# A change to a kernel

A Trainium2 kernel in raw Bass. Each change is traced through the code before it is run; then its result is given, and at the end why.

## The inputs

The reference program's inputs, by name, type and shape:

~~~text
x: float32 [8, 256, 160]
ctx_768: float32 [8, 512, 96]
L0_xattn_Wq: float32 [160, 160]
L0_xattn_Wk: float32 [96, 160]
L0_xattn_Wv: float32 [96, 160]
L0_xattn_Wq_ca: float32 [4, 160]
L0_xattn_Wk_ca: float32 [96, 160]
L0_xattn_Wv_ca: float32 [96, 160]
L0_xattn_Wout: float32 [160, 160]
L0_xattn_b_out: float32 [160]
L1_xattn_g1: float32 [160]
L1_xattn_be1: float32 [160]
L1_xattn_wq1: float32 [160, 1280]
L1_xattn_wk1: float32 [160, 1280]
L1_xattn_wv1: float32 [160, 1280]
L1_xattn_wo1: float32 [1280, 160]
L1_xattn_bo1: float32 [160]
L1_xattn_g2: float32 [160]
L1_xattn_be2: float32 [160]
L1_xattn_wq2: float32 [160, 1280]
L1_xattn_wk2: float32 [96, 1280]
L1_xattn_wv2: float32 [96, 1280]
L1_xattn_wo2: float32 [1280, 160]
L1_xattn_bo2: float32 [160]
L1_xattn_g3: float32 [160]
L1_xattn_be3: float32 [160]
L1_xattn_w_ff1: float32 [160, 1280]
L1_xattn_b_ff1: float32 [1280]
L1_xattn_w_ff2: float32 [640, 160]
L1_xattn_b_ff2: float32 [160]
~~~

## The kernel

This version passes the check below. Parts that the changes do not touch are left out, as marked.

~~~python
import math
from contextlib import ExitStack
import numpy as np
import concourse.bass as bass
from concourse import mybir
F32 = mybir.dt.float32
F32R = mybir.dt.float32r
BF16 = mybir.dt.bfloat16
F16 = mybir.dt.float16
ACT = mybir.ActivationFunctionType
ALU = mybir.AluOpType
AX = mybir.AxisListType
P = 128
NB, SEQ, HID = 8, 256, 160
QT = SEQ // P
# ... lines 16 to 18 left out
CTX, CDIM = 512, 96
HEADS, DH = 20, 64
# ... lines 21 to 25 left out
DV = DH + 1
# ... lines 27 to 30 left out
class Ring:
    BANKS = 3
    BEFORE = {"first": (), "steady": ("first", "steady"), "last": ("steady",), "tail": ("last",)}
    def __init__(self, units, periods=NB, apart=()):
        self.periods, self.apart = periods, apart
        self.keys = {kind: units(kind) for kind in ("first", "steady", "last", "tail")}
    def count(self, kind, period, pos, which=None):
# ... lines 38 to 50 left out
    def read(self, kind, period, key):
        return self.count(kind, period, self.keys[kind].index(key) + 1, False)
# ... lines 53 to 60 left out
        for before in self.BEFORE[kind]:
# ... lines 62 to 80 left out
def load_stacked(engine, out, w, semaphore):
    engine.dma_start(out, w[HA:HID, :][None, :, :].to_broadcast([REP, HB, w.shape[1]])).then_inc(semaphore, 16)
VECTORS = 5
def load_vectors(engine, g, be, bo, gain, shift, bo_row, semaphore):
# ... lines 85 to 88 left out
    engine.dma_start(bo_row[:, :], bo.rearrange("(a n) -> a n", a=1).to_broadcast([P, HID])).then_inc(semaphore, 16)
class SelfWeights:
# ... lines 91 to 106 left out
    def allocate_raw(self, stack):
        raw = stack.enter_context(self.nc.sbuf_tensor("sw_raw", [P, 2 * INNER], F32))
# ... lines 109 to 128 left out
        rows = slice(0, P) if part == "a" else slice(P // 2, P)
        high, low, stacked = (t[:, :] for t in {"q": self.q, "k": self.k, "v": self.v}[w])
        return (raw, high, low, rows) if part == "a" else (raw, stacked, stacked, rows)
    def high(self, engine, n):
        w, part = self.PIECES[n]
        engine.wait_ge(self.loaded["ab".index(part)], ("qkvo".index(w) + 1) * 16)
        raw, high, _, _ = self.operands(n)
# ... lines 136 to 138 left out
        raw, high, low, rows = self.operands(n)
        self.nc.gpsimd.tensor_tensor(low[rows], raw[rows], high[rows], ALU.subtract).then_inc(self.split, 1)
        engine.wait_ge(self.split, n + 1)
class CrossWeights:
# ... lines 143 to 157 left out
    def allocate_raw(self, stack):
        self.raw = [stack.enter_context(self.nc.sbuf_tensor(f"cw_raw{i}", [P, INNER], F32)) for i in range(2)]
# ... lines 160 to 169 left out
        rows = (slice(0, P), slice(0, P), slice(0, CDIM), slice(0, CDIM))[n]
# ... lines 171 to 180 left out
class LateRaw:
    def __init__(self, nc, stack, dram):
        self.dram = dram
        raw = stack.enter_context(nc.sbuf_tensor("lr_raw", [P, 4 * DFF], F32, side="right"))
# ... lines 185 to 204 left out
def attention(nc, name, cross, x, ident, ctx_dram, weights, background):
    KT = CTX // P if cross else SEQ // P
    KD = KT * P
    ROUNDS = KT // 2
    RB = ROUNDS * PAIRS
    MAX, MT, SCORE, WEIGH = 2, 3, 4, 5
    KEPT = 4
# ... lines 212 to 236 left out
    def items(kind, s):
        cur, more = kind != "tail", extras(kind, s)
        last = ROUNDS - 1
        out = []
        if (s >= MT and cur) or (s < MT and kind != "first"):
            out.append((0, ("mt", s)))
        out += [(0, key) for key in more[:2] if cross]
        weigh = (s >= WEIGH and cur) or (s < WEIGH and kind != "first")
        if cross:
            out += [(0, ("weigh", group)) for group in (0, 1) if weigh]
        if cur:
            out.append((last, ("proj", s)))
            if cross:
                out.append((last, ("kproj", s)))
        out += [(last, key) for key in (more[2:] if cross else more)]
        out += [(last, ("weigh", group)) for group in ((2, 3) if cross else range(4)) if weigh]
        return out
# ... lines 254 to 263 left out
        key = ("kproj" if cross else "proj", (s - MAX) % PAIRS)
# ... lines 265 to 272 left out
    with stack:
# ... lines 274 to 277 left out
        def sem(what):
            return stack.enter_context(nc.semaphore(f"{name}_{what}"))
# ... lines 280 to 304 left out
        maxima = sb("maxima", [P, 2, QT, 2, DH], F32)
# ... lines 306 to 309 left out
        recip = sb("recip", [P, 4], F32)
        attn = sb("attn", [P, QT, KEPT, P], F32)
# ... lines 312 to 314 left out
        max_bank = bank("max", 2)
        score_bank = bank("score", 2)
        pv_bank = bank("pv")
# ... lines 318 to 325 left out
        emptied = sem("emptied")
# ... lines 327 to 335 left out
        qk_hi = sem("qk_hi")
        max_filled = sem("max_filled")
        max_read = sem("max_read")
# ... lines 339 to 341 left out
        pv_done = sem("pv_done")
        recip_ready = sem("recip_ready")
        attn_ready = sem("attn_ready")
# ... lines 345 to 349 left out
        def _(sp):
# ... lines 351 to 365 left out
        def _(pool):
            def inverse_root(b):
                pool.wait_ge(var_ready, b + 1)
                nc.gpsimd.tensor_tensor(var_eps[:, :], mean_var[:, :, 1], eps[:, :], ALU.add).then_inc(var_eps_ready, 1)
# ... lines 370 to 376 left out
            def slot(kind, s, cur, prev, nxt):
                if s == 2 and nxt is not None:
                    inverse_root(nxt[0])
                if s == 4 and prev is not None:
                    rows = x[:, bass.ds(prev[0] * QT, QT), :]
                    nc.gpsimd.tensor_tensor(rows, rows, bo_row[:, None, :].to_broadcast([P, QT, HID]), ALU.add).then_inc(x_bo_ready, 1)
# ... lines 383 to 406 left out
        def _(act):
# ... lines 408 to 413 left out
            def extra(kind, period, key, batch):
                b, parity = batch
                what, _, i = key
                if what == "ln":
                    ln_transposed(kind, period, key, b)
                    return
                if what == "out":
                    return
                act.wait_ge(filled, ring.number(kind, period, key) + 1)
                bank_ = shared[ring.bank(kind, key)]
                if what == "ctx":
                    nc.scalar.copy(ctx_h[parity][:, :], bank_[0:CDIM, :]).then_inc(ctx_hi, 1)
                elif what == "v":
                    t, n = VU[i]
                    at, width = VN[n]
                    nc.scalar.copy(v_h[parity][:, t, at // DH:(at + width) // DH, 0:DH],
                                   bank_[:, 0:width].rearrange("p (h d) -> p h d", d=DH)).then_inc(v_hi, 1)
                elif what == "ot":
                    nc.scalar.copy(attn_th[:, 2 * i:2 * i + 2, :],
                                   bank_[:, :].rearrange("p (k q) -> p k q", k=2)).then_inc(attn_hi, 1)
            def projected(kind, s, cur, key):
# ... lines 435 to 438 left out
                nc.scalar.copy(qk_h[:, kept(parity, s), at:at + width], shared[ring.bank(kind, key)][:, 0:width]).then_inc(qk_hi, 1)
# ... lines 440 to 465 left out
        def _(dve):
# ... lines 467 to 474 left out
            def normalise(b):
                dve.wait_ge(rstd_ready, b + 1)
                for t in range(QT):
                    row = x[:, b * QT + t, :]
                    nc.vector.tensor_scalar(xn[:, t, 0, :], row[:, 0:HA], mean_var[:, t, 0:1], rstd[:, t:t + 1],
                                            ALU.subtract, ALU.mult)
                    ins = nc.vector.tensor_scalar(xn[:, t, 1, :].rearrange("p (r f) -> p r f", r=REP),
                                                  row[:, None, HA:HID].to_broadcast([P, REP, HB]),
                                                  mean_var[:, t, 0:1], rstd[:, t:t + 1], ALU.subtract, ALU.mult)
                ins.then_inc(xn_ready, 1)
            def extra(kind, period, key, batch):
                b, parity = batch
                what, _, i = key
                bank_ = shared[ring.bank(kind, key)]
                if what == "ln":
                    h, low = ln_h[parity], ln_l[parity]
                    dve.wait_ge(lnt_ready, b + 1)
                    nc.vector.tensor_copy(h[:, :, :], ln_t[:, :, :]).then_inc(emptied, 1)
                    dve.wait_ge(emptied, ring.read(kind, period, key))
                    nc.vector.tensor_tensor(low[:, :], ln_t[:, 0, :], h[:, 0, :], ALU.subtract)
                    nc.vector.tensor_tensor(h[HB:2 * HB, 1, :], ln_t[HB:2 * HB, 1, :], h[HB:2 * HB, 1, :], ALU.subtract)
                    nc.vector.tensor_tensor(h[3 * HB:P, 1, :], ln_t[3 * HB:P, 1, :], h[3 * HB:P, 1, :],
                                            ALU.subtract).then_inc(ln_ready, 1)
                elif what == "ctx":
                    dve.wait_ge(ctx_hi, b + 1)
                    nc.vector.tensor_tensor(ctx_l[parity][:, :], bank_[0:CDIM, :], ctx_h[parity][:, :],
                                            ALU.subtract).then_inc(emptied, 1)
                elif what == "v":
                    t, n = VU[i]
                    at, width = VN[n]
                    heads = slice(at // DH, (at + width) // DH)
                    dve.wait_ge(v_hi, b * len(VU) + i + 1)
                    nc.vector.tensor_tensor(v_l[parity][:, t, heads, :],
                                            bank_[:, 0:width].rearrange("p (h d) -> p h d", d=DH),
                                            v_h[parity][:, t, heads, 0:DH], ALU.subtract).then_inc(emptied, 1)
                elif what == "ot":
                    dve.wait_ge(attn_hi, b * (NCH // 2) + i + 1)
                    nc.vector.tensor_tensor(attn_tl[:, 2 * i:2 * i + 2, :],
                                            bank_[:, :].rearrange("p (k q) -> p k q", k=2),
                                            attn_th[:, 2 * i:2 * i + 2, :], ALU.subtract).then_inc(emptied, 1)
                elif what == "out":
                    dve.wait_ge(x_bo_ready, b + 1)
                    dve.wait_ge(filled, ring.number(kind, period, key) + 1)
                    row = x[:, b * QT + i, :]
                    nc.vector.tensor_tensor(row, bank_[:, 0:HID], row, ALU.add).then_inc(part_ready, 1)
                    dve.wait_ge(part_ready, b * QT + i + 1)
                    nc.vector.tensor_tensor(row, bank_[:, HID:2 * HID], row, ALU.add).then_inc(emptied, 1)
            def projected(kind, s, cur, key):
# ... lines 523 to 525 left out
                dve.wait_ge(qk_hi, (b * PAIRS + s) * halves + (2 if key[0] == "kproj" else 1))
                nc.vector.tensor_tensor(qk_l[:, kept(parity, s), at:at + width], shared[ring.bank(kind, key)][:, 0:width],
                                        qk_h[:, kept(parity, s), at:at + width], ALU.subtract).then_inc(emptied, 1)
            def slot(kind, s, cur, prev, nxt):
                period = cur[0] if cur is not None else NB
                for r in range(ROUNDS):
                    if (work := before(s, MAX, cur, prev)) is not None:
                        (b, _), p = work
                        dve.wait_ge(max_filled, b * RB + p * ROUNDS + r + 1)
# ... lines 535 to 539 left out
                        nc.vector.reduce_max(out, scores, AX.X).then_inc(max_read, 1)
# ... lines 541 to 551 left out
                if (work := before(s, WEIGH, cur, prev)) is not None:
                    (b, parity), p = work
                    dve.wait_ge(pv_done, b * PAIRS + p + 1)
                    sums = pv_bank[:, 0:4 * DV].rearrange("p (g d) -> p g d", d=DV)
                    nc.vector.reciprocal(recip[:, :], sums[:, :, DH]).then_inc(recip_ready, 1)
                    dve.wait_ge(recip_ready, b * PAIRS + p + 1)
                    out = attn[:, :, kept(parity, p), :].rearrange("p t (h d) -> p h t d", h=2)
                    nc.vector.tensor_tensor(out, pv_bank[:, 0:4 * DV].rearrange("p (h t d) -> p h t d", h=2, t=QT)[:, :, :, 0:DH],
                                            recip[:, :].rearrange("p (h t) -> p h t", h=2)[:, :, :, None].to_broadcast([P, 2, QT, DH]),
                                            ALU.mult).then_inc(attn_ready, 1)
# ... lines 562 to 568 left out
        def _(pe):
# ... lines 570 to 574 left out
            def extra(kind, period, key, batch):
                b, parity = batch
                what, _, i = key
# ... lines 578 to 589 left out
                elif what == "v":
# ... lines 591 to 594 left out
                    if cross:
                        if i == 0:
                            pe.wait_ge(emptied, ring.read(kind, period, ("ctx", key[1], 0)))
# ... lines 598 to 606 left out
                elif what == "ot":
                    pe.wait_ge(attn_ready, b * PAIRS + 2 * i + 2)
# ... lines 609 to 613 left out
                elif what == "out":
                    bank_ = claim(kind, period, key)
                    if i == 0:
                        pe.wait_ge(emptied, ring.read(kind, period, ("ot", "prev", 4)))
# ... lines 618 to 642 left out
            def find_max(kind, s, r, work, period):
# ... lines 644 to 657 left out
                mm.then_inc(max_filled, 1)
# ... lines 659 to 675 left out
            def weigh(kind, s, group, work):
                (b, parity), p = work
                j, t = group // QT, group % QT
                if group == 0:
                    pe.wait_ge(probs_split, b * RB + (p + 1) * ROUNDS)
                    after(pe, attn_ready, b * PAIRS + p)
                    if p == 0:
                        pe.wait_ge(emptied, ring.read(kind, b, ("v", "cur", len(VU) - 1)))
                at, head = group * DV, 2 * p + j
# ... lines 685 to 693 left out
                if group == 3:
                    mm.then_inc(pv_done, 1)
            def slot(kind, s, cur, prev, nxt):
                period = cur[0] if cur is not None else NB
                for r in range(ROUNDS):
# ... lines 699 to 702 left out
                    for at, key in items(kind, s):
                        if at != r:
                            continue
                        if key[0] == "mt":
                            (b, _), p = before(s, MT, cur, prev)
                            bank_ = claim(kind, period, key)
                            pe.wait_ge(max_read, b * RB + (p + 1) * ROUNDS)
# ... lines 710 to 725 left out
def feed_forward(nc, x, ident, w2, raw, out_dram):
# ... lines 727 to 729 left out
    with stack:
# ... lines 731 to 734 left out
        def sem(what):
            return stack.enter_context(nc.semaphore(f"{name}_{what}"))
# ... lines 737 to 793 left out
        def _(sp):
# ... lines 795 to 805 left out
        def _(pool):
            def inverse_root(b):
                pool.wait_ge(var_ready, b + 1)
                nc.gpsimd.tensor_tensor(var_eps[:, :], mean_var[:, :, 1], eps[:, :], ALU.add).then_inc(var_eps_ready, 1)
# ... lines 810 to 815 left out
            def period(cur, prev, nxt, third):
                if prev is not None:
                    b = prev[0]
                    rows = x[:, bass.ds(b * QT, QT), :]
                    nc.gpsimd.tensor_tensor(rows, rows, b2_row[:, None, :].to_broadcast([P, QT, HID]), ALU.add).then_inc(x_b2_ready, 1)
# ... lines 821 to 834 left out
        def _(act):
# ... lines 836 to 866 left out
        def _(dve):
# ... lines 868 to 876 left out
            def normalise(b):
                dve.wait_ge(rstd_ready, b + 1)
                after(dve, turned, b)
                for t in range(QT):
                    row = x[:, b * QT + t, :]
                    nc.vector.tensor_scalar(xn[:, t, 0, :], row[:, 0:HA], mean_var[:, t, 0:1], rstd[:, t:t + 1],
                                            ALU.subtract, ALU.mult)
                    ins = nc.vector.tensor_scalar(xn[:, t, 1, :].rearrange("p (r f) -> p r f", r=REP),
                                                  row[:, None, HA:HID].to_broadcast([P, REP, HB]),
                                                  mean_var[:, t, 0:1], rstd[:, t:t + 1], ALU.subtract, ALU.mult)
                ins.then_inc(xn_ready, 1)
            def ln_parts(b, parity):
# ... lines 889 to 891 left out
                nc.vector.scalar_tensor_tensor(h[:, 1, :], h[:, 1, :], low_rows[:, 0:1], ln_t[:, 1, :],
                                               ALU.mult, ALU.add).then_inc(ln_ready, 1)
            def result(b, t):
# ... lines 895 to 897 left out
                nc.vector.tensor_tensor(row, out_bank[t][:, 0:HID], row, ALU.add).then_inc(part_ready, 1)
                dve.wait_ge(part_ready, b * QT + t + 1)
                nc.vector.tensor_tensor(row, out_bank[t][:, HID:2 * HID], row, ALU.add).then_inc(y_ready, 1)
            def period(cur, prev, nxt, third):
                for j in range(FCH):
                    if cur is not None:
# ... lines 904 to 906 left out
                        nc.vector.scalar_tensor_tensor(hid[:, j, :], hid_bank[j][:, 0:SEQ], b1_col[:, j:j + 1],
                                                       gated[:, j, :], ALU.add, ALU.mult).then_inc(hid_ready, 1)
# ... lines 909 to 933 left out
        def _(pe):
# ... lines 935 to 977 left out
AH, AD, APAD = 8, 20, 32
APAIRS = AH // 2
TOK = 4
KEYS = CTX - TOK
AV = AD + 1
HT = AH * TOK
def shape_constants():
# ... lines 985 to 997 left out
    columns, at = {}, 0
    for what, part in parts.items():
# ... lines 1000 to 1002 left out
def pad_heads(engine_copy, out, raw):
    return engine_copy(out[:, :, 0:AD], raw.rearrange("p (h d) -> p h d", d=AD))
SETUP = ("wt", "w", "ct", "qk", "g2", "vt", "vo")
def thrice(w, rows):
    return w[rows, :, 1:1 + 3 * AD].rearrange("p h (b d) -> p h b d", b=3)
def once(w):
    return w.rearrange("p (h d) -> p h d", d=AD)[:, :, None, :].to_broadcast([w.shape[0], AH, 3, AD])
class Order:
    BANKS = 3
    def __init__(self, keys, apart):
# ... lines 1013 to 1015 left out
        for apart_ in self.apart:
            by_scalar += apart_
            self.by_scalar.append(by_scalar)
# ... lines 1019 to 1022 left out
    def read(self, key):
        n = self.place[key]
        return n + 1 - self.by_scalar[n]
    def turned(self, key):
        return self.by_scalar[self.place[key]]
    def free(self, key):
        n = self.place[key] - self.BANKS
        if n < 0:
            return 0, 0
        return (0, self.by_scalar[n]) if self.apart[n] else (n + 1 - self.by_scalar[n], 0)
def adapter(nc, x, x_dram, const, ident_tile, shapes, ctx_dram, l0, self_weights):
    name = "ad"
    KT = CTX // P
    KEY_ROWS = [P] * (KT - 1) + [KEYS - (KT - 1) * P]
    ROUNDS = KT // 2
    MAX, MT, SCORE, WEIGH = 2, 3, 4, 5
    KEPT = 4
    PR = 2 * ROUNDS
    UNITS = NB * APAIRS
    SLOTS = APAIRS * (NB - 1) + 11
# ... lines 1043 to 1048 stand in the diff
    def batch(g, offset):
        b, left = divmod(g - offset, APAIRS)
        return b if left == 0 and 0 <= b < NB else None
    def items(g):
        out = []
# ... lines 1054 to 1091 stand in the diff
    pre = [("ctx", 0), ("x", 0), ("wt",)]
    order = Order(pre + [key for g in range(SLOTS) for _, key in items(g) if key[0] not in ELSEWHERE], ("mt", "d1", "e1"))
    def issued(g, lag):
        return ROUNDS * max(0, min(UNITS, g - lag + 1))
    def extra_fills(g, first):
        return sum(4 * b + first + n < g for b in range(NB) for n in range(2))
    stack = ExitStack()
    with stack:
        def sb(what, shape, dt):
            return stack.enter_context(nc.sbuf_tensor(f"{name}_{what}", shape, dt))
        def bank(what, n=1):
            return stack.enter_context(nc.psum_tensor(f"{name}_{what}", [P, n * 512], F32))
        def sem(what):
            return stack.enter_context(nc.semaphore(f"{name}_{what}"))
# ... lines 1106 to 1123 left out
        v_h = [sb(f"v_h{j}", [P, KT, AH, AV], BF16) for j in two]
        v_l = [sb(f"v_l{j}", [P, KT, AH, AD], F16) for j in two]
        attn = [sb(f"attn{j}", [P, QT, HID], F32) for j in two]
        q_t = sb("q_t", [P, SEQ], F32R)
        k_t = sb("k_t", [P, KEYS], F32R)
        q_s = sb("q_s", [P, KEPT, SEQ], F32R)
        k_s = sb("k_s", [P, KEPT, CTX], F32R)
        maxima = sb("maxima", [P, 2, QT, 2, P // 2], F32)
        probs = sb("probs", [P, PR, 2, 512], F32)
        probs_l = sb("probs_l", [P, PR, 2, 512], F16)
        recip = sb("recip", [P, 4], F32)
# ... lines 1135 to 1144 left out
        top_q = sb("top_q", [CDIM, P], F32)
# ... lines 1146 to 1153 left out
        s2 = sb("s2", [CDIM, AH, TOK], F32)
# ... lines 1155 to 1160 left out
        early, at = probs[:, :, :, :].rearrange("p n j k -> p (n j k)"), [0]
# ... lines 1162 to 1177 left out
        early, at = probs_l[:, :, :, :].rearrange("p n j k -> p (n j k)").bitcast(F32), [0]
# ... lines 1179 to 1181 left out
        max_bank = bank("max", 2)
        score_bank = bank("score", 2)
        pv_bank = bank("pv")
# ... lines 1185 to 1197 left out
        emptied = sem("emptied")
# ... lines 1199 to 1202 left out
        qk_hi = sem("qk_hi")
        max_filled = sem("max_filled")
        max_read = sem("max_read")
# ... lines 1206 to 1208 left out
        pv_done = sem("pv_done")
        recip_ready = sem("recip_ready")
        attn_ready = sem("attn_ready")
# ... lines 1212 to 1216 left out
        top_filled = sem("top_filled")
        top_read = sem("top_read")
# ... lines 1219 to 1232 left out
        def _(sp):
            def rows(b):
                sp.dma_start(ctx_rows[b % 2][:, :, :], ctx_dram[b, :, :].rearrange("(t p) c -> p t c", p=P)).then_inc(rows_in[b % 2], 16)
            def last_columns(b):
                for t in range(QT):
                    sp.dma_start(x_last[b % 2][:, t, :].rearrange("p (r f) -> p r f", r=REP),
                                 x_dram[b, t * P:(t + 1) * P, None, HA:HID].to_broadcast([P, REP, HB])).then_inc(last_in[b % 2], 16)
# ... lines 1240 to 1244 left out
            sp.dma_start(raw_q[:, 1, :], w_last[None, :, :].to_broadcast([REP, HB, HID])).then_inc(proj_in, 16)
# ... lines 1246 to 1248 left out
            sp.dma_start(raw_qca[:, HID:].rearrange("p (r f) -> p r f", r=REP - 1),
                         l0["Wq_ca"][:, None, HA:HID].to_broadcast([TOK, REP - 1, HB])).then_inc(first_in, 16)
            sp.dma_start(raw_kca, l0["Wk_ca"]).then_inc(branch_in, 16)
            for b in range(NB):
                sp.dma_start(c_rep[:, b, :], ctx_dram[b, KEYS:CTX, :][None, :, :].to_broadcast([3 * AH, TOK, CDIM])).then_inc(tokens_in, 16)
# ... lines 1254 to 1273 left out
        def _(pool):
# ... lines 1275 to 1293 left out
            def mask_tokens(b):
                after(pool, q_scored, (b - 1) * 2)
                nc.gpsimd.tensor_tensor(c_m[b % 2][0:3 * HT, :, :], c_s[:, b, None, :].to_broadcast([3 * HT, AH, CDIM]),
                                        const["ht_mask"][0:3 * HT, :, None].to_broadcast([3 * HT, AH, CDIM]),
                                        ALU.mult).then_inc(cm_ready, 1)
            def slot(g):
# ... lines 1300 to 1303 left out
                if (b := batch(g, 8)) is not None:
# ... lines 1305 to 1307 left out
                    nc.gpsimd.tensor_tensor(rows, rows, bo_row[:, None, :].to_broadcast([P, QT, HID]), ALU.add).then_inc(x_bo_ready, 1)
# ... lines 1309 to 1314 left out
                if (b := batch(g, 4)) is not None:
                    pool.wait_ge(xv_hi, b + 1)
                    nc.gpsimd.tensor_tensor(xv_l[:, :, :, 0:AD], tokens(b), xv_h[:, :, :, 0:AD], ALU.subtract).then_inc(xv_ready, 1)
# ... lines 1318 to 1330 left out
        def _(act):
# ... lines 1332 to 1338 left out
            def extra(key):
                what, b = key[0], key[1]
                j = b % 2
                if what in ("out", "d2", "mq"):
                    return
                act.wait_ge(filled, order.filled(key))
                bank_ = shared[order.bank(key)]
                if what == "mt":
                    for half in HALF:
                        row = slice(half.start, half.start + 1)
                        ins = nc.scalar.copy(q_s[row, b % KEPT, :], bank_[row, 0:SEQ])
                    ins.then_inc(turned, 1)
                elif what == "q":
                    nc.scalar.copy(q_t[:, :], bank_[:, 0:SEQ]).then_inc(qk_hi, 1)
                elif what == "k":
                    nc.scalar.copy(k_t[:, :], bank_[:, 0:KEYS]).then_inc(qk_hi, 1)
                elif what == "x":
                    nc.scalar.copy(x_h[j][:, :, :], bank_[:, :].rearrange("p (c q) -> p c q", c=2)).then_inc(x_hi, 1)
                elif what == "ctx":
                    nc.scalar.copy(ctx_h[j][0:CDIM, :], bank_[0:CDIM, :]).then_inc(ctx_hi, 1)
                elif what == "v":
                    for c in range(2):
                        ins = nc.scalar.copy(v_h[j][:, 2 * key[2] + c, :, 0:AD], bank_[:, c * SEQ:(c + 1) * SEQ].rearrange(
                            "p (h d) -> p h d", d=APAD)[:, :, 0:AD])
                    ins.then_inc(v_hi, 1)
                elif what == "ot":
                    nc.scalar.copy(attn_th[:, :], bank_[:, 0:SEQ])
                    nc.scalar.copy(attn_tb[0:HB, :], bank_[0:HB, SEQ:2 * SEQ]).then_inc(attn_hi, 1)
                elif what == "rows":
                    after(act, q_scored, (b - 1) * 2)
                    nc.scalar.copy(r_s[j][0:3 * HT, :], bank_[0:3 * HT, 0:SEQ]).then_inc(r_hi, 1)
                elif what == "d1":
                    nc.scalar.copy(hs1_t[:, 0, :], bank_[:, 0:CDIM])
                    nc.scalar.copy(hs1_t[0:HB, 1, :], bank_[0:HB, CDIM:2 * CDIM]).then_inc(turned, 1)
                elif what == "e1":
                    rows = slice(b % 4 * HT, (b % 4 + 1) * HT)
                    nc.scalar.copy(p2_t[rows, :], bank_[0:HT, 0:CDIM]).then_inc(turned, 1)
                elif what == "e3":
                    nc.scalar.copy(branch[:, j, 0, :], bank_[0:CDIM, 0:HID]).then_inc(branch_hi, 1)
            def slot(g):
                for step in range(ROUNDS):
                    if (p := pair(g, SCORE)) is not None:
                        n = p * ROUNDS + step
                        if n == 0:
                            act.wait_ge(emptied, order.read(("vo",)))
# ... lines 1384 to 1387 left out
                    for at, key in items(g):
                        if at != step or key[0] in SETUP or key[0] in ("weigh", "top", "qw"):
                            continue
                        if key[0] == "s2":
                            act.wait_ge(emptied, order.read(("d2", key[1])))
                            nc.scalar.activation(p2[:, :, :], s2[:, :, :], ACT.Exp, scale=SCALE).then_inc(exp2, 1)
                        elif key[0] == "xv":
                            if key[1] > 0:
                                act.wait_ge(filled, order.filled(("qw", key[1] - 1)))
                            nc.scalar.copy(xv_h[:, :, :, 0:AD], tokens(key[1])).then_inc(xv_hi, 1)
                        elif key[0] == "qs":
                            _, b, t = key
                            act.wait_ge(q_scored, b * QT + t + 1)
                            if b > 0:
                                act.wait_ge(filled, order.filled(("qw", b - 1)))
                            nc.scalar.activation(probs_q[:, t, 0:AH * CDIM].rearrange("p (j k) -> p j k", j=2),
                                                 score_bank[:, :].rearrange("p (j k) -> p j k", j=2)[:, :, 0:APAIRS * CDIM],
                                                 ACT.Exp, scale=SCALE).then_inc(q_exped, 1)
                        else:
                            extra(key)
                if g in PIECE:
                    self_weights.high(act, PIECE[g])
            extra(("ctx", 0))
            extra(("x", 0))
# ... lines 1412 to 1418 left out
            nc.scalar.copy(wv_h[:, :, 0:AD], raw_v[:, :].rearrange("p (h d) -> p h d", d=AD)).then_inc(rounded, 1)
            nc.scalar.copy(wo_a[:, 0, :], raw_o[:, 0, :])
            nc.scalar.copy(wo_b[:, 0, :], raw_o[0:2 * HB, 1, :]).then_inc(rounded, 1)
            for g in range(SLOTS):
                slot(g)
        @block.vector
        def _(dve):
# ... lines 1426 to 1430 left out
            nc.vector.memset(wk_h[CDIM:CDIM + 1, :, 0:1].bitcast(F32), -1.0).then_inc(consts, 1)
            dve.wait_ge(rounded, 1)
            dve.wait_ge(zeroed, 4)
            nc.vector.tensor_tensor(thrice(wk_l, slice(0, CDIM)), once(raw_k[:, :]), thrice(wk_h, slice(0, CDIM)), ALU.subtract).then_inc(prepared, 1)
            dve.wait_ge(rounded, 2)
            dve.wait_ge(zeroed, 5)
            nc.vector.tensor_tensor(thrice(wq_l, whole), once(raw_q[:, 0, :]), thrice(wq_h, whole), ALU.subtract).then_inc(prepared, 1)
            dve.wait_ge(rounded, 3)
            nc.vector.tensor_tensor(thrice(wq_s, half), once(raw_q[half, 1, :]), thrice(wq_s, half), ALU.subtract).then_inc(prepared, 1)
            def extra(key):
                what, b = key[0], key[1]
                j, bank_ = b % 2, shared[order.bank(key)]
                if what == "q":
                    dve.wait_ge(qk_hi, b * 2 + 1)
                    nc.vector.scalar_tensor_tensor(q_s[:, b % KEPT, :], q_t[:, :], const["low_q"], bank_[:, 0:SEQ],
                                                   ALU.mult, ALU.add).then_inc(emptied, 1)
                elif what == "k":
                    dve.wait_ge(qk_hi, b * 2 + 2)
                    nc.vector.scalar_tensor_tensor(k_s[:, b % KEPT, 0:KEYS], k_t[:, :], const["low_k"], bank_[:, 0:KEYS],
                                                   ALU.mult, ALU.add).then_inc(emptied, 1)
                elif what == "x":
                    dve.wait_ge(x_hi, b + 1)
                    nc.vector.tensor_tensor(x_l[j][:, :], bank_[:, 0:SEQ], x_h[j][:, 0, :], ALU.subtract)
                    nc.vector.scalar_tensor_tensor(x_h[j][:, 1, :], x_h[j][:, 1, :], const["low_x"], bank_[:, SEQ:2 * SEQ],
                                                   ALU.mult, ALU.add).then_inc(emptied, 1)
                elif what == "ctx":
                    dve.wait_ge(ctx_hi, b + 1)
                    nc.vector.tensor_tensor(ctx_l[j][:, :], bank_[0:CDIM, :], ctx_h[j][0:CDIM, :], ALU.subtract).then_inc(emptied, 1)
                elif what == "v":
                    dve.wait_ge(v_hi, b * 2 + key[2] + 1)
                    for c in range(2):
                        ins = nc.vector.tensor_tensor(v_l[j][:, 2 * key[2] + c, :, :], bank_[:, c * SEQ:(c + 1) * SEQ].rearrange(
                            "p (h d) -> p h d", d=APAD)[:, :, 0:AD], v_h[j][:, 2 * key[2] + c, :, 0:AD], ALU.subtract)
                    ins.then_inc(emptied, 1)
                elif what == "ot":
# ... lines 1466 to 1468 left out
                elif what == "out":
                    t = key[2]
                    dve.wait_ge(x_bo_ready, b + 1)
                    dve.wait_ge(filled, order.filled(key))
                    row = x[:, b * QT + t, :]
                    nc.vector.tensor_tensor(row, bank_[:, 0:HID], row, ALU.add).then_inc(part_ready, 1)
                    dve.wait_ge(part_ready, b * QT + t + 1)
                    nc.vector.tensor_tensor(row, bank_[:, HID:2 * HID], row, ALU.add).then_inc(emptied, 1)
# ... lines 1477 to 1480 left out
                elif what == "mq":
                    rows = slice(CDIM, P)
                    dve.wait_ge(filled, order.filled(key))
                    nc.vector.tensor_tensor(c_m[j][rows, :, :], bank_[rows, None, 0:CDIM].to_broadcast([P - CDIM, AH, CDIM]),
                                            const["neg_eye"][rows, :, None].to_broadcast([P - CDIM, AH, CDIM]), ALU.mult).then_inc(emptied, 1)
                elif what == "d2":
                    scores = bank_[0:CDIM, 0:HT].rearrange("p (h t) -> p h t", t=TOK)
                    dve.wait_ge(filled, order.filled(key))
                    nc.vector.reduce_max(top2[:, :], scores, AX.X).then_inc(soft2, 1)
                    dve.wait_ge(soft2, b * 3 + 1)
                    nc.vector.tensor_tensor(s2[:, :, :], scores, top2[:, :, None].to_broadcast([CDIM, AH, TOK]), ALU.subtract).then_inc(emptied, 1)
                elif what == "qw":
                    dve.wait_ge(filled, order.filled(key))
                    sums = bank_[0:CDIM, 0:AH * AV].rearrange("p (h d) -> p h d", d=AV)
                    nc.vector.reciprocal(recip_q[:, :], sums[:, :, AD]).then_inc(recip_q_ready, 1)
                    dve.wait_ge(recip_q_ready, b + 1)
                    nc.vector.tensor_tensor(hs1[:, :].rearrange("p (h d) -> p h d", d=AD), sums[:, :, 0:AD],
                                            recip_q[:, :, None].to_broadcast([CDIM, AH, AD]), ALU.mult).then_inc(emptied, 1)
# ... lines 1499 to 1501 left out
            def second_softmax(b):
                dve.wait_ge(exp2, b + 1)
                nc.vector.reduce_sum(sum2[:, :], p2[:, :, :], AX.X).then_inc(soft2, 1)
                dve.wait_ge(soft2, b * 3 + 2)
                nc.vector.reciprocal(rec2[:, :], sum2[:, :]).then_inc(soft2, 1)
                dve.wait_ge(soft2, b * 3 + 3)
                nc.vector.tensor_tensor(p2n[:, :, :], p2[:, :, :], rec2[:, :, None].to_broadcast([CDIM, AH, TOK]), ALU.mult).then_inc(p2_ready, 1)
            def set_up(key):
                dve.wait_ge(filled, order.filled(key))
                what, bank_ = key[0], shared[order.bank(key)]
                if what == "wt":
                    nc.vector.tensor_copy(wqca_t, bank_[:, 0:2 * TOK].rearrange("p (c t) -> p c t", c=2)).then_inc(emptied, 1)
                elif what == "w":
                    nc.vector.tensor_copy(wq_t[:, key[1], :], bank_[:, 0:HID])
                    nc.vector.tensor_copy(wk_t[:, key[1], :], bank_[:, HID:HID + CDIM]).then_inc(emptied, 1)
                elif what == "ct":
                    nc.vector.tensor_copy(c_t, bank_[0:CDIM, 0:NB * HT].rearrange("p (b r) -> p b r", b=NB)).then_inc(emptied, 1)
                elif what == "qk":
                    nc.vector.tensor_copy(qk[:, key[1]::4, :], bank_[0:CDIM, 0:2 * HID].rearrange("p (h e) -> p h e", e=HID)).then_inc(emptied, 1)
                elif what == "g2":
                    for c, rows in enumerate((P, HB)):
                        ins = nc.vector.tensor_copy(g2[0:rows, c, :, :].rearrange("p b (h t) -> p b h t", t=TOK),
                                                    bank_[0:rows, c * SEQ:(c + 1) * SEQ].rearrange("p (h b t) -> p b h t", h=AH, b=NB))
                    ins.then_inc(emptied, 1)
                elif what == "vt":
                    for c, rows in enumerate((P, HB)):
                        mask = const["feature_a" if c == 0 else "feature_b"]
                        ins = nc.vector.tensor_tensor(v2_t[0:rows, c, :].rearrange("p (b h t) -> p b h t", b=NB, h=AH),
                                                      bank_[0:rows, c * SEQ:(c + 1) * SEQ].rearrange("p (b h t) -> p b h t", b=NB, h=AH),
                                                      mask[0:rows, None, :, None].to_broadcast([rows, NB, AH, TOK]), ALU.mult)
                    ins.then_inc(emptied, 1)
                elif what == "vo":
                    nc.vector.tensor_copy(vo[:, :, :], bank_[:, 0:2 * HID].rearrange("p (g n) -> p g n", g=2)).then_inc(emptied, 1)
            def diagonal():
                dve.wait_ge(emptied, order.read(("wt",)))
                dve.wait_ge(zeroed, 6)
                for c, m in enumerate(("feature_a", "feature_b")):
                    for r in range(3):
                        ins = nc.vector.tensor_tensor(diag[:, c, r, :].rearrange("p (h t) -> p h t", t=TOK),
                                                      wqca_t[:, c, None, :].to_broadcast([P, AH, TOK]),
                                                      const[m][:, :, None].to_broadcast([P, AH, TOK]), ALU.mult)
# ... lines 1543 to 1548 left out
            def split_tokens():
                dve.wait_ge(tokens_in, NB * 16)
                nc.vector.tensor_copy(c_s[:, :, :], c_rep).then_inc(tokens_ready, 1)
                dve.wait_ge(tokens_ready, 1)
                nc.vector.tensor_tensor(c_s[HT:2 * HT, :, :], c_rep[HT:2 * HT, :, :], c_s[HT:2 * HT, :, :], ALU.subtract).then_inc(tokens_ready, 1)
            def split_output():
                dve.wait_ge(rounded, 4)
                dve.wait_ge(zeroed, 8)
                nc.vector.tensor_tensor(wv_l[:, :, 0:AD], raw_v[:, :].rearrange("p (h d) -> p h d", d=AD), wv_h[:, :, 0:AD], ALU.subtract).then_inc(prepared, 1)
                dve.wait_ge(rounded, 5)
# ... lines 1559 to 1594 stand in the diff
            set_up(("wt",))
            diagonal()
            split_tokens()
            for g in range(SLOTS):
                if g == 1:
                    split_output()
                slot(g)
        @block.tensor
        def _(pe):
            ident = const["ident"]
            def claim(key):
                by_vector, by_scalar = order.free(key)
                after(pe, emptied, by_vector)
                after(pe, turned, by_scalar)
                return shared[order.bank(key)]
            def extra(key):
                what, b = key[0], key[1]
                j = b % 2
                if what == "mt":
                    bank_ = claim(key)
                    pe.wait_ge(max_read, (b + 1) * ROUNDS)
                    for t in range(QT):
                        mm = nc.tensor.transpose(bank_[:, t * P:(t + 1) * P], maxima[:, b % 2, t, :, :].rearrange("p j c -> p (j c)"), ident)
# ... lines 1618 to 1625 left out
                elif what == "ctx":
# ... lines 1627 to 1641 left out
                elif what == "ot":
                    pe.wait_ge(attn_ready, b * APAIRS + APAIRS)
# ... lines 1644 to 1647 left out
                elif what == "out":
                    bank_ = claim(key)
                    pe.wait_ge(emptied, max(order.read(("ot", b)), order.read(("e3", b))))
# ... lines 1651 to 1665 left out
                elif what == "mq":
                    pe.wait_ge(top_read, b * 2 + 2)
                    bank_ = claim(key)
                    mm = nc.tensor.transpose(bank_[:, 0:CDIM], top_q[:, :], ident[0:CDIM, 0:CDIM])
                elif what == "d1":
                    pe.wait_ge(emptied, order.read(("qw", b)))
# ... lines 1672 to 1674 left out
                elif what == "d2":
                    pe.wait_ge(turned, order.turned(("d1", b)))
# ... lines 1677 to 1684 left out
                elif what == "e3":
                    pe.wait_ge(turned, order.turned(("e1", b)))
# ... lines 1687 to 1690 left out
            def set_up(key):
# ... lines 1692 to 1698 left out
                elif what == "qk" and key[1] == 0:
                    pe.wait_ge(emptied, order.read(("w", 1)))
                elif what == "g2":
                    pe.wait_ge(emptied, order.read(("qk", 3)))
                elif what == "vt":
                    pe.wait_ge(out_in, OUT_LOADS * 16)
                    pe.wait_ge(emptied, order.read(("ct",)))
                elif what == "vo":
                    pe.wait_ge(emptied, order.read(("vt",)))
# ... lines 1708 to 1740 left out
            def project(key):
                what, p = key
                b, j, heads = p // APAIRS, p // APAIRS % 2, slice(p % APAIRS * 2, p % APAIRS * 2 + 2)
# ... lines 1744 to 1747 left out
                if p % APAIRS == 0:
                    pe.wait_ge(emptied, order.read(("x" if what == "q" else "ctx", b)))
                bank_ = claim(key)
                if what == "q":
                    passes = [(wq_h, x_h[j][:, 0, :]), (wq_h, x_l[j][:, :]), (wq_l, x_h[j][:, 0, :]), (wq_s, x_h[j][:, 1, :])]
                else:
                    passes = [(wk_h, ctx_h[j][0:CDIM + 1, 0:KEYS]), (wk_h, ctx_l[j][:, 0:KEYS]), (wk_l, ctx_h[j][0:CDIM, 0:KEYS])]
                width = SEQ if what == "q" else KEYS
                for n, (w, rhs) in enumerate(passes):
                    mm = nc.tensor.matmul(bank_[:, 0:width], cols(w)[0:rhs.shape[0], :], rhs, start=n == 0, stop=n == len(passes) - 1)
                mm.then_inc(filled, 1)
            def find_max(g, step, p):
                at = p % KEPT
                if step == 0:
                    pe.wait_ge(emptied, order.read(("k", p)))
                    after(pe, top_read, extra_fills(g, 1))
                after(pe, max_read, p * ROUNDS + step)
                for j, half in enumerate(HALF):
                    mm = nc.tensor.matmul(max_bank[:, j * 512:j * 512 + KEYS], q_s[half, at, step * P:(step + 1) * P],
                                          k_s[half, at, 0:KEYS], start=True, stop=True)
                mm.then_inc(max_filled, 1)
            def score(g, step, p):
                at, n = p % KEPT, p * ROUNDS + step
                if step == 0:
                    pe.wait_ge(turned, order.turned(("mt", p)))
                    after(pe, q_exped, extra_fills(g, 4))
                after(pe, exped, n)
                for c in range(2):
                    for j, half in enumerate(HALF):
                        mm = nc.tensor.matmul(score_bank[:, j * 512 + c * SEQ:j * 512 + (c + 1) * SEQ],
                                              k_s[half, at, (2 * step + c) * P:(2 * step + c + 1) * P], q_s[half, at, :],
                                              start=True, stop=True)
                mm.then_inc(scored, 1)
            def weigh(p, group):
                b, h, t = p // APAIRS, group // QT, group % QT
                j = b % 2
                if group == 0:
                    pe.wait_ge(probs_split, (p + 1) * ROUNDS)
                    after(pe, attn_ready, p)
                    if p % APAIRS == 0:
                        pe.wait_ge(emptied, order.read(("v", b, 1)))
                head, at = p % APAIRS * 2 + h, group * AV
                for c in range(KT):
                    rows, n = slice(0, KEY_ROWS[c]), (p * ROUNDS + c // 2) % PR
# ... lines 1792 to 1794 left out
                    nc.tensor.matmul(pv_bank[:, at:at + AV], hi, v_h[j][rows, c, head, :], start=c == 0, stop=False)
                    nc.tensor.matmul(pv_bank[:, at:at + AD], hi, v_l[j][rows, c, head, :], start=False, stop=False)
                    mm = nc.tensor.matmul(pv_bank[:, at:at + AV], lo, v_h[j][rows, c, head, :], start=False, stop=c == KT - 1)
                if group == 3:
                    mm.then_inc(pv_done, 1)
            def top(g, b, n):
                j = b % 2
                if n == 0:
                    pe.wait_ge(emptied, order.read(("rows", b)))
                    pe.wait_ge(cm_ready, b + 1)
                after(pe, top_read, b * 2 + n)
                after(pe, max_read, issued(g, MAX))
# ... lines 1807 to 1809 left out
                mm.then_inc(top_filled, 1)
            def token_scores(g, b, t):
                j = b % 2
                if t == 0:
                    pe.wait_ge(emptied, order.read(("mq", b)))
# ... lines 1815 to 1897 left out
~~~

## The check

Each version is built for the chip and then run in the instruction-level simulator with its race detector on. The run must end, and the outputs must be finite and agree with the reference within bounds. A version can fail by a data race, a semaphore race, a deadlock, NaN or inf, wrong values, a read of memory that it has not written, or a refusal by the build. The simulator fills memory that was never written with NaN and refuses most reads of bytes that still belong to an earlier tile.

## Change 1, to the kernel above

~~~diff
--- before.py
+++ after.py
@@ -1043,6 +1043,7 @@
     SCALE = float(AD) ** -0.5
     HALF = (slice(0, P // 2), slice(P // 2, P))
     WIDE = AH * CDIM + P - CDIM
+    DEFER = 4
     PIECE = {8: 0, 10: 1, 13: 2, 15: 3, 18: 4, 20: 5, 24: 6}
     def pair(g, lag):
         return g - lag if 0 <= g - lag < UNITS else None
@@ -1054,38 +1055,39 @@
         def add(step, what, offset, *n):
             if (b := batch(g, offset)) is not None:
                 out.append((step, (what, b, *n)))
+        def groups(step):
+            if (p := pair(g, WEIGH)) is not None:
+                out.extend((step, ("weigh", p, 2 * step + n)) for n in range(2))
+        groups(0)
         if (p := pair(g, MT)) is not None:
             out.append((0, ("mt", p)))
+        add(0, "e1", 9)
+        if (p := pair(g, 0)) is not None:
+            out += [(0, ("k", p)), (0, ("q", p))]
+        add(0, "d1", 7)
         add(0, "s2", 8)
-        add(0, "v", 4, 1)
-        add(0, "e3", 9)
-        add(0, "d1", 7)
-        if (b := batch(g, -1)):
-            out.append((0, ("ctx", b)))
-        add(0, "out", 10, 0)
-        add(0, "out", 10, 1)
-        if (p := pair(g, WEIGH)) is not None:
-            out += [(0, ("weigh", p, group)) for group in (0, 1)]
-        if (p := pair(g, 0)) is not None:
-            out += [(1, ("q", p)), (1, ("k", p))]
+        groups(1)
+        add(1, "top", 1, 0)
+        add(1, "top", 2, 1)
         if g < 4:
             out += [(1, key) for key in ([("w", 0), ("w", 1), ("ct",)], [("qk", n) for n in range(4)],
                                          [("g2",), ("vt",)], [("vo",)])[g]]
-        add(1, "top", 1, 0)
-        add(1, "top", 2, 1)
+        add(1, "ot", 9)
+        add(1, "v", 4, 1)
         add(1, "xv", 4)
-        if (b := batch(g, -3)):
-            out.append((1, ("x", b)))
-        add(1, "ot", 9)
-        add(1, "rows", 0)
+        add(1, "out", 10, 0)
         add(1, "mq", 3)
-        add(1, "d2", 7)
-        add(1, "v", 3, 0)
-        add(1, "e1", 8)
-        if (p := pair(g, WEIGH)) is not None:
-            out += [(1, ("weigh", p, group)) for group in (2, 3)]
         add(1, "qs", 4, 0)
         add(1, "qs", 5, 1)
+        add(1, "rows", 0)
+        if (b := batch(g, -3)):
+            out.append((1, ("ctx", b)))
+        if (b := batch(g, -4)):
+            out.append((1, ("x", b)))
+        add(1, "out", 10, 1)
+        add(1, "v", 3, 0)
+        add(1, "d2", 7)
+        add(1, "e3", 9)
         add(1, "qw", 6)
         return out
     ELSEWHERE = ("weigh", "top", "qs", "s2", "xv")
@@ -1559,36 +1561,48 @@
                 nc.vector.tensor_copy(pick[:, :], const["pick"][0:CDIM, :])
                 nc.vector.tensor_tensor(wo_a[:, 1, :], raw_o[:, 0, :], wo_a[:, 0, :], ALU.subtract)
                 nc.vector.tensor_tensor(wo_b[:, 1, :], raw_o[0:2 * HB, 1, :], wo_b[:, 0, :], ALU.subtract).then_inc(prepared, 1)
+            def maximum(p, step):
+                dve.wait_ge(max_filled, p * ROUNDS + step + 1)
+                nc.vector.reduce_max(maxima[:, p % 2, step, :, 0], max_bank[:, :].rearrange("p (j k) -> p j k", j=2)[:, :, 0:KEYS],
+                                     AX.X).then_inc(max_read, 1)
+            def normalise(p):
+                dve.wait_ge(pv_done, p + 1)
+                groups = pv_bank[:, 0:4 * AV]
+                nc.vector.reciprocal(recip[:, :], groups.rearrange("p (g d) -> p g d", d=AV)[:, :, AD]).then_inc(recip_ready, 1)
+                dve.wait_ge(recip_ready, p + 1)
+                head = p % APAIRS * 2
+                out = attn[p // APAIRS % 2][:, :, head * AD:(head + 2) * AD].rearrange("p t (h d) -> p h t d", h=2)
+                nc.vector.tensor_tensor(out, groups.rearrange("p (h t d) -> p h t d", h=2, t=QT)[:, :, :, 0:AD],
+                                        recip[:, :].rearrange("p (h t) -> p h t", h=2)[:, :, :, None].to_broadcast([P, 2, QT, AD]),
+                                        ALU.mult).then_inc(attn_ready, 1)
+            def units(g, step):
+                for at, key in items(g):
+                    if at != step or key[0] in ("weigh", "mt", "d1", "e1", "qs", "xv", "s2", "top"):
+                        continue
+                    if key[0] in SETUP:
+                        set_up(key)
+                    else:
+                        extra(key)
             def slot(g):
-                for step in range(ROUNDS):
-                    if (p := pair(g, MAX)) is not None:
-                        dve.wait_ge(max_filled, p * ROUNDS + step + 1)
-                        nc.vector.reduce_max(maxima[:, p % 2, step, :, 0], max_bank[:, :].rearrange("p (j k) -> p j k", j=2)[:, :, 0:KEYS],
-                                             AX.X).then_inc(max_read, 1)
-                    for at, key in items(g):
-                        if at != step or key[0] in ("weigh", "mt", "d1", "e1", "qs", "xv"):
-                            continue
-                        if key[0] in SETUP:
-                            set_up(key)
-                        elif key[0] == "s2":
-                            second_softmax(key[1])
-                        elif key[0] == "top":
-                            _, b, n = key
-                            dve.wait_ge(top_filled, b * 2 + n + 1)
-                            nc.vector.reduce_max(top_q[:, CDIM + 4 * n:CDIM + 4 * n + 4],
-                                                 max_bank[0:CDIM, :].rearrange("p (h k) -> p h k", h=4), AX.X).then_inc(top_read, 1)
-                        else:
-                            extra(key)
-                if (p := pair(g, WEIGH)) is not None:
-                    dve.wait_ge(pv_done, p + 1)
-                    groups = pv_bank[:, 0:4 * AV]
-                    nc.vector.reciprocal(recip[:, :], groups.rearrange("p (g d) -> p g d", d=AV)[:, :, AD]).then_inc(recip_ready, 1)
-                    dve.wait_ge(recip_ready, p + 1)
-                    head = p % APAIRS * 2
-                    out = attn[p // APAIRS % 2][:, :, head * AD:(head + 2) * AD].rearrange("p t (h d) -> p h t d", h=2)
-                    nc.vector.tensor_tensor(out, groups.rearrange("p (h t d) -> p h t d", h=2, t=QT)[:, :, :, 0:AD],
-                                            recip[:, :].rearrange("p (h t) -> p h t", h=2)[:, :, :, None].to_broadcast([P, 2, QT, AD]),
-                                            ALU.mult).then_inc(attn_ready, 1)
+                p = pair(g, MAX)
+                if p is not None:
+                    maximum(p, 0)
+                if g > DEFER:
+                    units(g - 1, 1)
+                units(g, 0)
+                if p is not None:
+                    maximum(p, 1)
+                if (v := pair(g, WEIGH)) is not None:
+                    normalise(v)
+                for n in range(2):
+                    if (b := batch(g, 1 + n)) is not None:
+                        dve.wait_ge(top_filled, b * 2 + n + 1)
+                        nc.vector.reduce_max(top_q[:, CDIM + 4 * n:CDIM + 4 * n + 4],
+                                             max_bank[0:CDIM, :].rearrange("p (h k) -> p h k", h=4), AX.X).then_inc(top_read, 1)
+                if (b := batch(g, 8)) is not None:
+                    second_softmax(b)
+                if g < DEFER or g == SLOTS - 1:
+                    units(g, 1)
             dve.wait_ge(shapes_in, 16)
             extra(("ctx", 0))
             extra(("x", 0))
~~~

### Trace

**Step 1. The hunks.**
- Hunk 1: adds `DEFER = 4`, a constant of the issue loop.
- Hunk 2: reorders `items(g)`.
  - `k` and `q` move from step 1 to step 0, with `k` first.
  - `e1` moves from offset 8 to 9, in step 0.
  - `v` 1, `e3` and both `out` units move to step 1.
  - `ctx` goes from -1 to -3, `x` from -3 to -4.
  - Touched: the three `shared` banks through `Order`, plus `emptied`, `turned`, `filled`, `qk_hi`, and the buffers `q_s`, `k_s`, `q_t`, `k_t`, `x_h`, `ctx_h`, `v_h`, `c_m`.
- Hunk 3: the Vector loop is split into `maximum`, `normalise` and `units`. Step-1 units of slot g run in slot g+1. The `top` reduction and `second_softmax` become direct calls.

**Step 2. Is every Vector unit still run once, in ring order?** For g = 0..3, `if g < DEFER or g == SLOTS - 1:` runs `units(g, 1)` at the slot's end. At g=4 neither end applies, and g=5 runs `units(4, 1)` through `if g > DEFER:`. SLOTS = 4·7+11 = 39, so g=38 runs `units(37, 1)`, `units(38, 0)` and `units(38, 1)`. The order is always slot g-1 step 1 then slot g step 0, which is the order `Order` was given. `emptied` counts keep their meaning.

**Step 3. Does deferral starve the three banks?** Ring units in step 1 of a steady slot, by g mod 4:
- 0: `v` 1, `rows`, `x`.
- 1: `ot`, `ctx`, `e3`.
- 2: `out`, `out`, `qw`.
- 3: `mq`, `v` 0, `d2`.

That is three each, so their claims look back only to step-0 units, which `units(g, 0)` empties before `maximum(p, 1)`. The next slot's `mt` claims the first deferred unit. Vector empties that after `maximum(p, 0)`, which needs only `find_max(g, 0)`. The slot body of the tensor queue is left out. With `find_max` ahead of the items, as the count waits suggest, no cycle closes. Slots 0 to 3 hold more units but are not deferred.

**Step 4. Cross-unit waits after the moves.**
- `top(b, 0)` at 4b+1 needs `rows` of slot 4b, emptied at the start of slot 4b+1, or in slot 0 for b=0.
- `qs` at 4b+4 needs `mq` of 4b+3, emptied before or at that slot's start.
- `d1` at 4b+7 needs `qw` of 4b+6. `s2` at 4b+8 needs `d2` of 4b+7. Both are emptied by `units(g-1, 1)`.
- `second_softmax` at 4b+8 precedes `e1` at 4b+9, and `e3` follows in step 1.
- `out` at 4b+10 needs `ot` and `e3` of 4b+9, emptied at the start of that slot.
- `weigh` at 4b+5 needs `v` 1 of 4b+4, likewise emptied early in slot 4b+5.

All are reachable.

**Step 5. Does the earlier `x` and `ctx` overwrite live data?** `x(b)` is issued at slot 4b-4. The last `q` reading that buffer, of batch b-2, is at 4b-5, earlier on the tensor queue; the write waits for `filled` of `x(b)`. Matmuls complete in program order by the Trainium skill's page "TensorE: Matmul & The Clock Gate", so those reads are over. `ctx(b)` at 4b-3 follows `v` 1 of batch b-2 at 4b-4. Both hold. The loads behind them are in lines left out.

**Step 6. Swapping `k` and `q`: `qk_hi`.** Scalar now copies `k` first (2p+1), then `q` (2p+2). Vector's `k` waits `b * 2 + 2`, so it waits for both copies; its `q` then waits for 2p+1, already met. The `q` projection claims a bank whose reader does not depend on Vector's `k(p)`, so no cycle appears.

**Step 7. Swapping them: `find_max`.** It waits `order.read(("k", p))`, which once implied `q` and no longer does. Is `q_s` covered? In slot p+1, `k(p+1)` claims n-3. In slot 6 that is `q5` itself (`q5`, `ctx2`, `mt`, `k6`), in slot 7 it is `q6` itself, and in the other slots it is a later Vector unit. For p=31, `v` 0 of slot 31 claims `q31`'s bank. The tensor queue has therefore passed an `emptied` count covering `q(p)` before slot p+2. The dropped implication is replaced by the claims.

**Step 8. `q_t` and `k_t` reuse.** Scalar's next copy waits for `filled`, behind a claim of `k(p+1)` that covers `q(p)` on Vector. Ordered.

**Step 9. `q_s` and `k_s` reuse.** There are KEPT = 4 slots, indexed `p % KEPT`. In slot g the scores are for p = g-4 (`SCORE` = 4), while the projected pair is p = g. Both index g % 4. At g=4, `score` for pair 0 reads
`k_s[half, at, (2 * step + c) * P:(2 * step + c + 1) * P], q_s[half, at, :]`
at step 0 and again at step 1, with at = 0. In the same slot Vector writes `k_s[:, b % KEPT, 0:KEYS]` and `q_s[:, b % KEPT, :]` for pair 4, also index 0.

Previously `k` and `q` were step-1 items, so the step-1 score could be issued ahead of their projections, and `filled` put the Vector writes after both reads. Now they are step-0 items. Does anything hold the write until the step-1 score?
- Vector's `k(4)` waits only `qk_hi` ≥ 10.
- Scalar's copies wait only `filled` of `k(4)` and `q(4)`, and stand in its step 0, before its step-1 exponential.
- The projections are issued with step-0 items.
- `units(g, 0)` stands before `maximum(p, 1)`.

Step-1 `score` additionally waits `after(pe, exped, n)` with n=1, which delays it further without delaying the write.

**Step 10. What the missing lines could change.** The tensor slot body is not printed, and the diff leaves it alone. `score(g, step, p)` takes a step, and Scalar's loop does one exponential per step and then that step's items, which points to the same interleaving on the tensor queue. Issuing both scores before all step-0 items would save this. In the interleaved order the second score's reads of `k_s` and `q_s` at index 0 have no edge to Vector's overwrites. The step-1 read could also pick up pair 4's keys and queries.

**Step 11. Remaining places.** `normalise` still follows `pv_done`, and `attn_ready` keeps its count. `top` still follows `maximum(p, 1)`, matching `after(pe, max_read, issued(g, MAX))`. No new operand or space is added.

**Step 12. Forecast.** The deferral and ring counts hold. The fault expected first is at slot 4: Vector rewriting `k_s` and `q_s` index 0 for pair 4 while the step-1 score of pair 0 still has to read it, unordered. The race detector should report that before any comparison of values. The doubt is the unprinted tensor slot body.

Verdict before the run: it fails with a data race (chance of passing: 13 in 100).

### Result

The version failed with a data race.

~~~text
RaceCondition: Single-core race (core 0)
WRITE(ad_k_s) without proper synchronization with prior op READ(ad_k_s) which is PE instruction #137, but this WRITE is only synchronized with PE instructions through #134.
Prior Instruction I-2131 :  PE Matmult wait:S[ad_exped]>=1 out=[dt.float32@ad_score_set:[[1024, 128], [1, 256]]] in=[dt.float32r@ad_q_s_set:[[1024, 64], [1, 256]], dt.float32r@ad_k_s_set+256:[[2048, 64], [1, 128]]] start_tensor_calc=True stop_tensor_calc=True tile_size=(64, 128) tile_position=(0, 0) 
Current Instruction I-1202 : DVE TensorScalarPtr wait:S[ad_qk_hi]>=10 out=[dt.float32r@ad_k_s_set:[[2048, 128], [1, 508]]] in=[dt.float32r@ad_k_t_set:[[508, 128], [1, 508]], dt.float32@shape_consts_set+409:[[419, 128], [1, 1]], dt.float32@ad_shared1_set:[[512, 128], [1, 508]]] op0=AluOpType.mult reverse0=False op1=AluOpType.add reverse1=False apply_transpose=False is_tensor_scalar_addr=False is_scalar_tensor_tensor=True is_tensor_tensor_scan=False negate_second_output=False  update:S[ad_emptied]++1
~~~

## Trying a fix

Step 9 found it. I-1202 is Vector's `k` of pair 4, waiting only `ad_qk_hi` >= 10; #137 is pair 0's second score, reading `k_s` from 256 at `ad_exped` >= 1. The same index follows every KEPT pairs. Vector must wait for `scored` before `k` and the `q` behind it.

~~~diff
--- before.py
+++ after.py
@@ -1449,4 +1449,5 @@
                 elif what == "k":
                     dve.wait_ge(qk_hi, b * 2 + 2)
+                    after(dve, scored, (b - KEPT + 1) * ROUNDS)
                     nc.vector.scalar_tensor_tensor(k_s[:, b % KEPT, 0:KEYS], k_t[:, :], const["low_k"], bank_[:, 0:KEYS],
                                                    ALU.mult, ALU.add).then_inc(emptied, 1)
~~~

For pair 4 the count is 2, met by both scores of pair 0; later pairs keep that distance, and `q` follows `k` on Vector. The second score needs slot 4's first maximum and first exponential, neither behind this wait, so no cycle is expected. No space or increment is added. The remaining risk is a fault hidden behind this one, likely in left-out loads or waits that the earlier `x` and `ctx` disturb. Chance of passing: 70 in 100.

The patched version passed the check.

The run confirms that Vector's `k` can wait for `scored` without a deadlock or a further race; the patched version was not run on a chip. The wait cures the fault for `k_s` and, by Vector's order, for `q_s`, and the change stays whole. It gives up the overlap of these writes with the second score. `find_max` still rests on claims for `q`; waiting for `q` there would say it outright. The place of `find_max` in the forecast rests on left-out lines.

## Why change 1 failed

The rule comes from the code and the message: every reader of a rotating slot must be ordered before its rewrite. With `KEPT` equal to `SCORE`, the rewrite falls in the slot of the last read. In the kernel before the change the projections were step-1 items, so `filled`, and through it `qk_hi`, also covered the second score. A chip would be exposed too: the Trainium skill's architecture page calls unsynchronised concurrent access to the same memory a real hazard.

The trace in hindsight. The forecast was right, and step 9 decided it.

Step 3 is false in two places. The first is the clause "step-0 units, which `units(g, 0)` empties". That function skips `mt`, `d1` and `e1`, which Scalar drains through `turned`. The first step-1 unit claims `mt`'s bank in steady slots with g mod 4 = 0 or 2 and `e1`'s with 1; with 3, the third claims `d1`'s. The slip is harmless here. The second is "Slots 0 to 3 hold more units": only slots 0 and 1 hold more than three step-1 ring units (five each), while slot 2 holds two (`g2`, `vt`) and slot 3 three (`vo`, `mq`, `v` 0). This is harmless too, since none of these slots is deferred.

Step 10, and step 3's placing of `find_max`, rested on the unprinted tensor slot body. The result settles step 10's doubt: the step-1 score follows the work that the write waited for. The `q_s` half of step 9 is not named by the message; it is likely the same race, and in the patched version it is closed because `q` follows `k` on Vector.

To carry over. When a producer moves earlier within a software-pipelined slot, recount the rotating buffer: if the depth equals the lag to the last reader, check that every step of that reader is ordered before the work the overwrite waits for, or make the overwrite wait for that reader's own count.
